# A change to a kernel

A Trainium2 kernel in Tile for eight cores. Each change is traced through the code before it is run; then its result is given, and at the end why.

## The inputs

From the reference program:

~~~python
kernel_name = 'mk_flamingo_gated_d1_seqx_r8_f7473f'
~~~

The reference program's inputs, by name, type and shape, before any split over the cores:

~~~text
x: bfloat16 [8, 256, 128]
ctx_512: bfloat16 [8, 64, 64]
g_xattn: bfloat16 [1]
g_ffn: bfloat16 [1]
L0_xattn_Wk: bfloat16 [128, 128]
L0_xattn_bk: bfloat16 [128]
L0_xattn_Wq: bfloat16 [128, 128]
L0_xattn_bq: bfloat16 [128]
L0_xattn_Wv: bfloat16 [128, 128]
L0_xattn_bv: bfloat16 [128]
L0_xattn_Wck: bfloat16 [64, 128]
L0_xattn_bck: bfloat16 [128]
L0_xattn_Wcq: bfloat16 [128, 128]
L0_xattn_bcq: bfloat16 [128]
L0_xattn_Wcv: bfloat16 [64, 128]
L0_xattn_bcv: bfloat16 [128]
L0_xattn_Wp: bfloat16 [128, 128]
L0_xattn_bp: bfloat16 [128]
L0_ffn_Wr: bfloat16 [128, 8]
L0_ffn_br: bfloat16 [8]
L0_ffn_ln_g: bfloat16 [128]
L0_ffn_ln_b: bfloat16 [128]
L0_ffn_W1: bfloat16 [8, 128, 512]
L0_ffn_b1: bfloat16 [8, 512]
L0_ffn_W2: bfloat16 [8, 512, 128]
L0_ffn_b2: bfloat16 [8, 128]
~~~

## The kernel

This version passes the check below.

~~~python
import numpy as np
from concourse import bass, mybir
F32, F16, B16 = mybir.dt.float32, mybir.dt.float16, mybir.dt.bfloat16
AF, OP = mybir.ActivationFunctionType, mybir.AluOpType
EPS = 1e-5
EPS2 = EPS * EPS / (1.0 + EPS)
CLN = float((1.0 + EPS) ** -0.5)
SHIFT = 3.5
SCALE = float(1.0 / np.sqrt(8.0))
ET = mybir.EngineType
BRANCH = [ET.PE, ET.Activation, ET.DVE, ET.Pool, ET.SP]
ALL_OK = 128
DVE_EXPERTS = (1, 3, 5, 7)
def input_shard_spec():
    s = ("core_a", "core_b", "hbm")
    return {"x": (s, None, None), "ctx_512": (s, None, None)}
def kernel(tc, ins, outs):
    from contextlib import ExitStack
    nc = tc.nc
    V, S, G, T = nc.vector, nc.scalar, nc.gpsimd, nc.tensor
    out = outs[0]
    var = (np.arange(128) // 8) % 4
    cf = np.zeros((128, 32), np.float32)
    for j in range(4):
        cf[:, j] = var == j
    cf[:, 4] = (var == 0) | (var == 1)
    cf[:, 5] = (var == 2) | (var == 3)
    for r in range(4):
        for p in range(2):
            cf[:, 17 + 2 * r + p] = (np.arange(128) // 32 == r) & (var % 2 == p)
        cf[:, 25 + r] = np.arange(128) // 32 == r
    cf[:, 8:16] = np.arange(8)[None]
    cf[:, 16] = -SHIFT
    c16 = np.eye(128, dtype=np.float16)
    thr = np.empty((128, 2, 32), np.float32)
    for t in range(2):
        thr[:, t, 0:16] = (2.0**-15 * (np.arange(128) + 128 * t + 1))[:, None]
        thr[:, t, 16:32] = 2.0**-15 * 64
    thr_d = nc.inline_tensor(thr, name="thr")
    cf_d = nc.inline_tensor(cf, name="cf")
    id32_d = nc.inline_tensor(np.eye(128, dtype=np.float32), name="id32")
    c16_d = nc.inline_tensor(c16, name="c16")
    W = {k: ins["L0_xattn_" + k] for k in ("Wk", "Wq", "Wv", "Wck", "Wcq", "Wcv", "Wp")}
    bia = {k: ins["L0_xattn_" + k] for k in ("bk", "bq", "bv", "bck", "bcq", "bcv", "bp")}
    Fn = {k: ins["L0_ffn_" + k] for k in ("Wr", "br", "ln_g", "ln_b", "W1", "b1", "W2", "b2")}
    with ExitStack() as es:
        cp = es.enter_context(tc.sbuf_pool(name="const", bufs=1))
        wk = es.enter_context(tc.sbuf_pool(name="work", bufs=2))
        pp = es.enter_context(tc.sbuf_pool(name="probs", bufs=16))
        hp = es.enter_context(tc.sbuf_pool(name="hid", bufs=6))
        sl = es.enter_context(tc.sbuf_pool(name="slow", bufs=1))
        ps = es.enter_context(tc.psum_pool(name="ps", bufs=4))
        pa = es.enter_context(tc.psum_pool(name="pa", bufs=1))
        pe = es.enter_context(tc.psum_pool(name="pe", bufs=2))
        def load(eng, shape, dtype, src, name):
            t = cp.tile(shape, dtype, name=name)
            eng.dma_start(out=t[:], in_=src)
            return t
        SY = nc.sync
        rows = cp.tile([6, 128], B16, name="rows")
        rb = cp.tile([1, 384], B16, name="rb")
        def row(eng, i, n):
            eng.dma_start(out=rows[i : i + 1, :], in_=n[:].unsqueeze(0))
        ms = tc.manual_schedule()
        ms.__enter__()
        x_sb = load(SY, [128, 2, 128], B16, ins["x"][0].rearrange("(t p) c -> p t c", p=128), "x_sb")
        k16 = load(S, [128, 128], F16, c16_d[:, :], "k16")
        row(G, 0, bia["bq"])
        wkk = load(SY, [128, 128], B16, W["Wk"][:, :], "wk")
        cst = load(S, [128, 32], F32, cf_d[:, :], "cst")
        row(G, 1, bia["bk"])
        wq = load(SY, [128, 128], B16, W["Wq"][:, :], "wq")
        row(G, 2, bia["bcq"])
        half = cp.tile([128, 2], F32, name="half")
        V.memset(half[:, 0:1], -0.5)
        V.memset(half[:, 1:2], 0.5)
        zf = cp.tile([128, 512], F16, name="zf")
        V.memset(zf[:], 0.0)
        warm = cp.tile([1, 2], F32, name="warm")
        S.activation(warm[:, 0:1], zf[0:1, 0:1], AF.Exp)
        ctx = load(S, [64, 64], B16, ins["ctx_512"][0], "ctx")
        wcq = load(SY, [128, 128], B16, W["Wcq"][:, :], "wcq")
        wck = load(S, [64, 128], B16, W["Wck"][:, :], "wck")
        row(G, 3, bia["bck"])
        wv = load(SY, [128, 128], B16, W["Wv"][:, :], "wv")
        wcv = load(S, [64, 128], B16, W["Wcv"][:, :], "wcv")
        gg = cp.tile([128, 2], B16, name="gg")
        id16 = k16[:]
        onec = cp.tile([128, 1], F16, name="onec")
        V.memset(onec[:], 1.0)
        ones = cp.tile([1, 128], F16, name="ones")
        V.memset(ones[:], 1.0)
        va = cp.tile([128, 2, 16, 9], F16, name="va")
        V.memset(va[:], 1.0)
        vcx = cp.tile([128, 4, 2, 2, 9], F16, name="vcx")
        V.memset(vcx[:], 0.0)
        V.memset(vcx[0:64, :, :, 0, 8:9], 1.0)
        V.memset(vcx[64:128, :, :, 1, 8:9], 1.0)
        zrow = cp.tile([1, 32, 9], B16, name="zrow")
        V.memset(zrow[:], 0.0)
        V.memset(zrow[:, :, 8:9], 1e-30)
        zrow = zrow[:].rearrange("p h d -> p (h d)")
        def warmup(dst, n):
            for _ in range(n):
                T.matmul(dst, zf[:, 0:128], zf[:], start=True, stop=True, skip_group_check=True)
        f_ps = ps.tile([128, 512], F32, name="f_ps", tag="s")
        warmup(f_ps[:], 8)
        st = cp.tile([128, 2, 6], F32, name="st")
        mv = [cp.tile([128, 2], F32, name=f"mv{t}") for t in range(2)]
        rs = [cp.tile([128, 2], F32, name=f"rs{t}") for t in range(2)]
        xn = [cp.tile([128, 128], F16, name=f"xn{t}") for t in range(2)]
        xnT = cp.tile([128, 256], F16, name="xnT")
        for t in range(2):
            V.bn_stats(st[:, t, :], x_sb[:, t, :])
            V.bn_aggr(mv[t][:], st[:, t, :])
            V.tensor_scalar(rs[t][:, 1:2], mv[t][:, 1:2], EPS, None, OP.add)
            G.tensor_tensor(rs[t][:, 0:1], rs[t][:, 1:2], half[:, 0:1], OP.pow)
        rT_ps = pe.tile([128, 6], F32, name="rT_ps", tag="y")
        T.matmul(rT_ps[:, 0:4], rows[0:4, :], id16[0:4, 0:4], start=True, stop=True)
        rowsT = cp.tile([128, 6], F32, name="rowsT")
        S.copy(rowsT[:, 0:4], rT_ps[:, 0:4])
        qmb = cp.tile([128, 2, 4, 128], F16, name="qmb")
        qm = [qmb[:, t] for t in range(2)]
        kT = cp.tile([128, 128], F16, name="kT")
        km = [cp.tile([128, 4, 128], F16, name=f"km{t}") for t in range(2)]
        qcm = cp.tile([128, 2, 256], F16, name="qcm")
        kcm = cp.tile([128, 8, 64], F16, name="kcm")
        for t in range(2):
            V.tensor_scalar(xn[t][:], x_sb[:, t, :], mv[t][:, 0:1], rs[t][:, 0:1], OP.subtract, OP.mult)
        def xpose(t):
            xT_ps = ps.tile([128, 128], F32, name=f"xT_ps{t}", tag="s")
            T.matmul(xT_ps[:], xn[t][:], id16, start=True, stop=True)
            S.copy(xnT[:, t * 128 : t * 128 + 128], xT_ps[:])
        def proj_qk(t):
            c = slice(t * 128, t * 128 + 128)
            if t == 0:
                q_ps = ps.tile([128, 128], F32, name="q_ps", tag="s")[:]
                k_ps = ps.tile([128, 128], F32, name="k_ps", tag="s")[:]
            else:
                q_ps, k_ps = A[1][:, 0:128], A[1][:, 128:256]
            T.matmul(q_ps, wq[:], xnT[:, c], start=True, stop=True, skip_group_check=True)
            T.matmul(k_ps, wkk[:], xnT[:, c], start=True, stop=True, skip_group_check=True)
            if t == 0:
                S.activation(kT[:], k_ps, AF.Identity, bias=rowsT[:, 1:2])
            return q_ps, k_ps
        def kmask(t, k_ps):
            V.scalar_tensor_tensor(
                km[t][:], k_ps.unsqueeze(1).to_broadcast([128, 4, 128]), rowsT[:, 1:2],
                cst[:, 25:29].unsqueeze(2).to_broadcast([128, 4, 128]), OP.add, OP.mult,
            )
        def qmask(t, q_ps):
            V.scalar_tensor_tensor(
                qm[t], q_ps.unsqueeze(1).to_broadcast([128, 4, 128]), rowsT[:, 0:1],
                cst[:, 0:4].unsqueeze(2).to_broadcast([128, 4, 128]), OP.add, OP.mult,
            )
        A = [pa.tile([128, 512], F32, name=f"A{t}") for t in range(2)]
        Y = [a[:, 0:288].rearrange("p (h d) -> p h d", d=9) for a in A]
        X2 = [a[:, 256:384] for a in A]
        xpose(0)
        q0_ps, k0_ps = proj_qk(0)
        qmask(0, q0_ps)
        kmask(0, k0_ps)
        xpose(1)
        cT_ps = pe.tile([64, 64], F32, name="cT_ps", tag="y")
        T.matmul(cT_ps[:], ctx[:], id16[0:64, 0:64], start=True, stop=True)
        ctxT = cp.tile([64, 2, 64], B16, name="ctxT")
        S.copy(ctxT[:], cT_ps[:].unsqueeze(1).to_broadcast([64, 2, 64]))
        G.dma_start(out=rb[:, 0:128], in_=bia["bv"][:].unsqueeze(0))
        G.dma_start(out=gg[:, 0:1], in_=ins["g_xattn"][:].unsqueeze(0).to_broadcast([128, 1]))
        G.dma_start(out=rb[:, 128:256], in_=bia["bcv"][:].unsqueeze(0))
        G.dma_start(out=gg[:, 1:2], in_=ins["g_ffn"][:].unsqueeze(0).to_broadcast([128, 1]))
        G.dma_start(out=rb[:, 256:384], in_=bia["bp"][:].unsqueeze(0))
        pbm = cp.tile([128, 4, 8, 8], F16, name="pbm")
        G.memset(pbm[:], 0.0)
        row2 = cp.tile([2, 128], B16, name="row2")
        SY.dma_start(out=row2[0:1, :], in_=Fn["ln_g"][:].unsqueeze(0))
        SY.dma_start(out=row2[1:2, :], in_=Fn["ln_b"][:].unsqueeze(0))
        b2r = load(G, [8, 128], B16, Fn["b2"][:, :], "b2r")
        wp = load(SY, [128, 128], B16, W["Wp"][:, :], "wp")
        wr = load(SY, [128, 8], B16, Fn["Wr"][:, :], "wr")
        brb = load(SY, [128, 8], B16, Fn["br"][:].unsqueeze(0).to_broadcast([128, 8]), "brb")
        id32 = load(SY, [128, 128], F32, id32_d[:, :], "id32")
        thr_sb = load(SY, [128, 2, 32], F32, thr_d[:, :, :], "thr_sb")
        b1r = load(SY, [8, 512], B16, Fn["b1"][:, :], "b1r")
        w1 = cp.tile([128, 8, 512], B16, name="w1")
        w2 = cp.tile([128, 8, 4, 128], B16, name="w2")
        for a in range(0, 8, 4):
            SY.dma_start(out=w1[:, a : a + 4, :], in_=Fn["W1"][a : a + 4].rearrange("e d f -> d e f"))
            SY.dma_start(
                out=w2[:, a : a + 4, :, :], in_=Fn["W2"][a : a + 4].rearrange("e (p c) d -> p e c d", c=4)
            )
        def proj_kc():
            kc_ps = pe.tile([128, 64], F32, name="kc_ps", tag="y")
            T.matmul(kc_ps[:], wck[:], ctxT[:, 0, :], start=True, stop=True)
            V.scalar_tensor_tensor(
                kcm[:], kc_ps[:].unsqueeze(1).to_broadcast([128, 8, 64]), rowsT[:, 3:4],
                cst[:, 17:25].unsqueeze(2).to_broadcast([128, 8, 64]), OP.add, OP.mult,
            )
        def proj_qc():
            qc_ps = A[0][:, 0:256]
            T.matmul(qc_ps, wcq[:], xnT[:], start=True, stop=True)
            return qc_ps
        def qcmask(t, qc_ps):
            c = slice(t * 128, t * 128 + 128)
            V.scalar_tensor_tensor(
                qcm[:, :, c], qc_ps[:, c].unsqueeze(1).to_broadcast([128, 2, 128]), rowsT[:, 2:3],
                cst[:, 4:6].unsqueeze(2).to_broadcast([128, 2, 128]), OP.add, OP.mult,
            )
        def proj_v(kb):
            v_ps = pe.tile([128, 128], F32, name="v_ps", tag="y")
            T.matmul(v_ps[:], ones[:], rb[:, 0:128], start=True, stop=False)
            T.matmul(v_ps[:], xnT[:, kb * 128 : kb * 128 + 128], wv[:], start=False, stop=True)
            V.tensor_copy(va[:, kb, :, 0:8], v_ps[:].rearrange("p (h d) -> p h d", d=8))
        def proj_vc():
            vc_ps = pe.tile([128, 128], F32, name="vc_ps", tag="y")
            T.matmul(vc_ps[:], ones[:], rb[:, 128:256], start=True, stop=False)
            T.matmul(vc_ps[:], ctxT[:].rearrange("c a k -> c (a k)"), wcv[:], start=False, stop=True)
            vcv = vc_ps[:].rearrange("p (ra s d) -> p ra s d", s=2, d=8)
            for s in range(2):
                pr = slice(64 * s, 64 * s + 64)
                V.tensor_copy(vcx[pr, :, :, s, 0:8].rearrange("p r a d -> p (r a) d"), vcv[pr, :, s, :])
        def soft(s_ps):
            p = pp.tile([128, 512], F16, name="p", tag="p")
            S.activation(p[:], s_ps[:], AF.Exp, bias=cst[:, 16:17], scale=SCALE)
            return p
        def sp_first():
            banks = [ps.tile([128, 512], F32, name="s_ps", tag="s") for _ in LO]
            for s_ps in banks:
                warmup(s_ps[:], 1)
            for r, s_ps in zip(LO, banks):
                g = slice(32 * r, 32 * r + 32)
                T.matmul(s_ps[:], kT[g, :], qm[0][g, :, :].rearrange("p j q -> p (j q)"), start=True, stop=True)
            res = [soft(s_ps) for s_ps in banks]
            for p in res:
                diag(p)
            return res
        def sp(t, kb, rr, dummy=0):
            res = []
            for r in rr:
                s_ps = ps.tile([128, 512], F32, name="s_ps", tag="s")
                warmup(s_ps[:], dummy)
                T.matmul(s_ps[:], km[kb][:, r, :], qm[t].rearrange("p j q -> p (j q)"), start=True, stop=True)
                res.append(soft(s_ps))
            return res
        def cpr(t):
            res = []
            for rr in ((0, 1), (2, 3)):
                s_ps = ps.tile([128, 512], F32, name="s_ps", tag="s")
                for i, r in enumerate(rr):
                    T.matmul(
                        s_ps[:, 256 * i : 256 * i + 256],
                        kcm[:, 2 * r : 2 * r + 2, :].rearrange("p a k -> p (a k)"),
                        qcm[:, :, t * 128 : t * 128 + 128],
                        start=True, stop=True,
                    )
                p = pp.tile([128, 512], F16, name="p", tag="p")
                S.activation(p[:], s_ps[:], AF.Exp, bias=cst[:, 16:17], scale=SCALE)
                res.append(p)
            return res
        def yzero(t):
            T.matmul(A[t][:, 0:288], ones[:], zrow, start=True, stop=False, skip_group_check=True)
        def pv_self(t, kb, r, p):
            for j in range(4):
                T.matmul(
                    Y[t][:, 4 * r + j, :], p[:, j * 128 : j * 128 + 128], va[:, kb, 4 * r + j, :],
                    start=False, stop=False, skip_group_check=True,
                )
        def pv_cross(t, P):
            for r in range(4):
                for a in range(2):
                    i = 16 + 4 * r + 2 * a
                    o = 256 * (r % 2) + 128 * a
                    T.matmul(
                        Y[t][:, i : i + 2, :], P[r // 2][:, o : o + 128], vcx[:, r, a, :, :],
                        start=False, stop=False, skip_group_check=True,
                    )
        def ynorm_a(t):
            rz = wk.tile([128, 32], F32, name="rz")
            V.reciprocal(rz[:], Y[t][:, :, 8])
            return rz
        ok = cp.tile([128, 2, 32], F16, name="ok")
        def flag(t, rz):
            w = wk.tile([128, 32], F32, name="w")
            V.tensor_tensor(w[:], rz[:], thr_sb[:, t, :], OP.mult)
            V.scalar_tensor_tensor(ok[:, t, :], rz[:], 1.0 / 6e4, w[:], OP.is_ge, OP.is_gt)
        def ynorm_b(t, rz):
            yn = wk.tile([128, 2, 128], F16, name="yn")
            V.tensor_tensor(
                yn[:].rearrange("p s (h d) -> p (s h) d", d=8), Y[t][:, :, 0:8],
                rz[:].unsqueeze(2).to_broadcast([128, 32, 8]), OP.mult,
            )
            return yn
        kept = {}
        def keep(t, name, shape, dtype):
            if (t, name) not in kept:
                kept[t, name] = cp.tile(shape, dtype, name=f"{name}_{t}")
            return kept[t, name]
        def ytrans(t, yn):
            T.matmul(A[t][:, 0:128], yn[:, 0, :], id16, start=True, stop=False, skip_group_check=True)
            T.matmul(A[t][:, 0:128], yn[:, 1, :], id16, start=False, stop=False, skip_group_check=True)
            for lhsT, rhs in ((id16, x_sb[:, t, :]), (ones[:], bpt[:])):
                T.matmul(X2[t], lhsT, rhs, start=False, stop=False, skip_group_check=True)
            yT = keep(t, "yT", [128, 128], F16)
            if t == 0:
                V.tensor_scalar(yT[:], A[t][:, 0:128], th[:, 0:1], None, OP.mult)
            else:
                S.activation(yT[:], A[t][:, 0:128], AF.Copy, scale=th[:, 0:1])
            return yT
        def yproj(t, yT):
            T.matmul(X2[t], yT[:], wp[:], start=False, stop=False, skip_group_check=True)
        def norm_a(t):
            s6 = keep(t, "s6", [128, 6], F32)
            m2 = keep(t, "m2", [128, 2], F32)
            V.bn_stats(s6[:], X2[t])
            V.bn_aggr(m2[:], s6[:])
            ve = keep(t, "ve", [128, 2], F32)
            V.tensor_scalar(ve[:, 0:1], m2[:, 1:2], EPS2, None, OP.add)
            V.tensor_scalar(ve[:, 1:2], m2[:, 1:2], EPS, None, OP.add)
            r2 = keep(t, "r2", [128, 1], F32)
            r1 = keep(t, "r1", [128, 2], F32)
            G.tensor_tensor(r2[:], ve[:, 0:1], half[:, 0:1], OP.pow)
            G.tensor_tensor(r1[:, 0:1], ve[:, 1:2], half[:, 0:1], OP.pow)
            G.tensor_tensor(r1[:, 1:2], ve[:, 0:1], half[:, 1:2], OP.pow)
            rho = keep(t, "rho", [128, 1], F32)
            G.tensor_tensor(rho[:], r1[:, 0:1], r1[:, 1:2], OP.mult)
            return m2, r2, rho
        def zcalc(t, m2, r2):
            z = keep(t, "z", [128, 128], F32)
            V.tensor_scalar(z[:], X2[t], m2[:, 0:1], r2[:], OP.subtract, OP.mult)
            return z
        def zpose(t, z, z_ps=None):
            pool, tag = (ps, "s") if t == 0 else (pe, "y")
            z_ps = pool.tile([128, 136], F32, name="z_ps", tag=tag) if z_ps is None else z_ps
            T.transpose(z_ps[:, 0:128], z[:], id32[:])
            hT = keep(t, "hT", [128, 128], F16)
            zT = keep(t, "zT", [128, 128], F32)
            if t == 0:
                V.tensor_scalar(hT[:], z_ps[:, 0:128], lng[:], lnT[:, 1:2], OP.mult, OP.add)
            else:
                S.activation(hT[:], z_ps[:, 0:128], AF.Identity, bias=lnT[:, 1:2], scale=lng[:])
            S.copy(zT[:], z_ps[:, 0:128])
            return hT, z_ps, zT
        def zlog(z_ps, zT):
            lg_ps = z_ps[:, 128:136]
            T.matmul(lg_ps, zT[:], wr32[:], start=True, stop=True, skip_group_check=True)
            return lg_ps
        def route(t, lg_ps, rho):
            lg = keep(t, "lg", [128, 8], F32)
            V.scalar_tensor_tensor(lg[:], lg_ps, rho[:], brb[:], OP.mult, OP.add)
            mx = keep(t, "mx", [128, 8], F32)
            V.max(mx[:], lg[:])
            return lg, mx
        def route_i(t, lg, mx):
            ix = keep(t, "ix", [128, 8], mybir.dt.uint32)
            nm = keep(t, "nm", [128, 2], F32)
            V.tensor_scalar(nm[:, 0:1], mx[:, 0:1], -1.0, None, OP.mult)
            V.max_index(ix[:], mx[:], lg[:])
            ex = keep(t, "ex", [128, 8], F32)
            sm = keep(t, "sm", [128, 1], F32)
            S.activation(ex[:], lg[:], AF.Exp, bias=nm[:, 0:1], accum_out=sm[:])
            return ix, nm, sm
        def route_g(t, ix, nm, sm):
            V.tensor_copy(nm[:, 1:2], ix[:, 0:1])
            gt = keep(t, "gt", [128, 2], F32)
            V.reciprocal(gt[:, 0:1], sm[:])
            V.tensor_scalar(gt[:, 1:2], gt[:, 0:1], th[:, 1:2], None, OP.mult)
            gm = keep(t, "gm", [128, 8], F16)
            V.tensor_scalar(gm[:], cst[:, 8:16], nm[:, 1:2], gt[:, 1:2], OP.is_equal, OP.mult)
            return gm
        def bias2(t, gm):
            gT_ps = A[t][0:8, 128:256]
            T.matmul(gT_ps, gm[:], id16, start=False, stop=False, skip_group_check=True)
            gmT = wk.tile([8, 128], F16, name="gmT")
            S.copy(gmT[:], gT_ps)
            T.matmul(X2[t], gmT[:], b2c[:], start=False, stop=False, skip_group_check=True)
        U, H = {}, {}
        def up(t, e, hT):
            if (t, e) not in U:
                U[t, e] = ps.tile([128, 4, 128], F32, name="u", tag="s")
            u = U[t, e]
            for c in range(4):
                T.matmul(u[:, c, :], w1[:, e, c:512:4], hT[:], start=True, stop=True)
        def relu(t, e, cs=range(4)):
            u = U[t, e]
            if (t, e) not in H:
                H[t, e] = hp.tile([128, 4, 128], F16, name="h", tag="h")
            h = H[t, e]
            if e in DVE_EXPERTS:
                V.tensor_tensor(h[:], u[:], nb16[:, :, e].unsqueeze(2).to_broadcast([128, 4, 128]), OP.max)
            else:
                for c in cs:
                    S.activation(h[:, c, :], u[:, c, :], AF.Relu, bias=b1T[:, c, e : e + 1])
        def down(t, e, ye):
            h = H[t, e]
            for c in range(4):
                T.matmul(
                    ye[:, e % 4, :], h[:, c, :], w2[:, e, c, :], start=c == 0, stop=c == 3, skip_group_check=True
                )
        def gate_a(t, hf, ye, gm, eng=V):
            ym = wk.tile([128, 4, 128], F16, name="ym")
            eng.tensor_tensor(
                ym[:], ye[:], gm[:, 4 * hf : 4 * hf + 4].unsqueeze(2).to_broadcast([128, 4, 128]), OP.mult
            )
            return ym
        def gate_b(t, ym):
            for e in range(4):
                T.matmul(X2[t], id16, ym[:, e, :], start=False, stop=False, skip_group_check=True)
        def gate_c(t, ye, gm):
            for i in range(0, 4, 2):
                ym = wk.tile([128, 2, 128], F16, name="ymh")
                V.tensor_tensor(
                    ym[:], ye[:, i : i + 2, :], gm[:, 4 + i : 6 + i].unsqueeze(2).to_broadcast([128, 2, 128]), OP.mult
                )
                for e in range(2):
                    T.matmul(X2[t], id16, ym[:, e, :], start=False, stop=False, skip_group_check=True)
        def newye():
            return pe.tile([128, 4, 128], F32, name="ye", tag="y")
        def fin(t):
            ot = cp.tile([128, 128], B16, name=f"ot{t}")
            S.copy(ot[:], X2[t])
            return ot
        def diag(p):
            pv = p[:].rearrange("p (h q) -> p h q", h=4)
            G.affine_select(pv, pv, [[0, 4], [1, 128]], OP.is_ge, 0.0, base=0, channel_multiplier=-1)
        def slow():
            sa, sb, sc = (U[0, e][:].rearrange("p c q -> p (c q)") for e in (1, 2, 3))
            yf = sl.tile([128, 2, 2, 128], F16, name="yf")
            mask = sl.tile([128, 2, 256], F32, name="mask")
            V.memset(mask[:], 0.0)
            for t in range(2):
                G.affine_select(
                    mask[:, t, :], mask[:, t, :], [[-1, 256]], OP.is_ge, -1e30, base=128 * t, channel_multiplier=1
                )
            with tc.For_i(0, 2) as t:
                qs = sl.tile([128, 4, 128], F16, name="qs")
                V.tensor_copy(qs[:].unsqueeze(1), qmb[:, bass.ds(t, 1), :, :])
                qcs = sl.tile([128, 2, 128], F16, name="qcs")
                V.tensor_copy(qcs[:], qcm[:, :, bass.ds(t * 128, 128)])
                for r in range(4):
                    sm = sl.tile([128, 4, 256], F32, name="sm")
                    for jj, bank in enumerate((sa, sb)):
                        for j in range(2):
                            for kb in range(2):
                                o = 256 * j + 128 * kb
                                T.matmul(
                                    bank[:, o : o + 128], qs[:, 2 * jj + j, :], km[kb][:, r, :],
                                    start=True, stop=True, skip_group_check=True,
                                )
                        V.tensor_tensor(
                            sm[:, 2 * jj : 2 * jj + 2, :], bank.rearrange("p (j k) -> p j k", j=2),
                            mask[:, bass.ds(t, 1), :].to_broadcast([128, 2, 256]), OP.add,
                        )
                    for a in range(2):
                        T.matmul(
                            sa[:, 128 * a : 128 * a + 128], qcs[:, a, :],
                            kcm[:, 2 * r : 2 * r + 2, :].rearrange("p a k -> p (a k)"),
                            start=True, stop=True, skip_group_check=True,
                        )
                    cv = sa[:, 0:256].rearrange("p (j k) -> p j k", j=4)
                    m = sl.tile([128, 8], F32, name="m")
                    V.reduce_max(m[:, 0:4], sm[:], axis=mybir.AxisListType.X)
                    V.reduce_max(m[:, 4:8], cv, axis=mybir.AxisListType.X)
                    V.tensor_tensor(sm[:], sm[:], m[:, 0:4].unsqueeze(2).to_broadcast([128, 4, 256]), OP.subtract)
                    sx = sl.tile([128, 4, 64], F32, name="sx")
                    V.tensor_tensor(sx[:], cv, m[:, 4:8].unsqueeze(2).to_broadcast([128, 4, 64]), OP.subtract)
                    pw = sl.tile([128, 4, 256], F16, name="pw")
                    px = sl.tile([128, 4, 64], F16, name="px")
                    S.activation(pw[:], sm[:], AF.Exp, scale=SCALE)
                    S.activation(px[:], sx[:], AF.Exp, scale=SCALE)
                    y_ps = sc[:, 0:72].rearrange("p (h d) -> p h d", d=9)
                    T.matmul(sc[:, 0:72], ones[:], zrow[:, 0:72], start=True, stop=False, skip_group_check=True)
                    for kb in range(3):
                        n = 4 if kb < 2 else 2
                        for j in range(n):
                            src = (
                                pw[:, j, kb * 128 : kb * 128 + 128]
                                if kb < 2
                                else px[:, 2 * j : 2 * j + 2, :].rearrange("p a k -> p (a k)")
                            )
                            T.matmul(
                                sb[:, 128 * j : 128 * j + 128], src, id16, start=True, stop=True, skip_group_check=True
                            )
                        pt = sl.tile([128, 4, 128], F16, name="pt")
                        S.copy(pt[:, 0:n, :], sb[:, 0 : 128 * n].rearrange("p (j q) -> p j q", j=n))
                        for j in range(n):
                            dst, rhs = (
                                (y_ps[:, j, :], va[:, kb, 4 * r + j, :])
                                if kb < 2
                                else (y_ps[:, 4 + 2 * j : 6 + 2 * j, :], vcx[:, r, j, :, :])
                            )
                            T.matmul(dst, pt[:, j, :], rhs, start=False, stop=False, skip_group_check=True)
                    rx = sl.tile([128, 8], F32, name="rx")
                    V.reciprocal(rx[:], y_ps[:, :, 8])
                    for i in range(2):
                        V.tensor_tensor(
                            yf[:, bass.ds(t, 1), i, 32 * r : 32 * r + 32].rearrange("p o (h d) -> p (o h) d", d=8),
                            y_ps[:, 4 * i : 4 * i + 4, 0:8],
                            rx[:, 4 * i : 4 * i + 4].unsqueeze(2).to_broadcast([128, 4, 8]), OP.mult,
                        )
            for t in range(2):
                yproj(t, ytrans(t, yf[:, t]))
            n = norm_a(0)
            h0, *zz = zpose(0, zcalc(0, *n[:2]), sa[:, 0:136])
            route_i(0, *route(0, zlog(*zz), n[2]))
            for e in range(4):
                up(0, e, h0)
            relu(0, 0)
            relu(0, 1)
        LO, HI = (0, 1), (2, 3)
        P0 = sp_first()
        proj_kc()
        qc_ps = proj_qc()
        P0 += sp(0, 0, HI)
        qcmask(0, qc_ps)
        q1_ps, k1_ps = proj_qk(1)
        every = [cp.tile([128, 8, 128], B16, name=f"every{t}") for t in range(2)]
        qmask(1, q1_ps)
        kmask(1, k1_ps)
        for p in P0[2:]:
            diag(p)
        wr32 = cp.tile([128, 8], F32, name="wr32")
        G.tensor_copy(wr32[:], wr[:])
        C0 = cpr(0)
        qcmask(1, qc_ps)
        proj_v(0)
        proj_vc()
        th = cp.tile([128, 2], F32, name="th")
        S.activation(th[:], gg[:], AF.Tanh)
        bpt = cp.tile([1, 128], F16, name="bpt")
        V.tensor_scalar(bpt[:], rb[:, 256:384], th[0:1, 0:1], None, OP.mult)
        P11 = sp(1, 1, LO, dummy=1)
        yzero(0)
        for r in LO:
            pv_self(0, 0, r, P0[r])
        P11 += sp(1, 1, HI)
        for p in P11:
            diag(p)
        lnT = cp.tile([128, 2], F32, name="lnT")
        l_ps = pe.tile([128, 34], F32, name="l_ps", tag="y")
        ln_ps, b1_ps = l_ps[:, 0:2], l_ps[:, 2:34].rearrange("p (c e) -> p c e", c=4)
        T.matmul(ln_ps, row2[:], id16[0:2, 0:2], start=True, stop=True, skip_group_check=True)
        for c in range(4):
            T.matmul(b1_ps[:, c, :], b1r[:, c:512:4], id16[0:8, 0:8], start=True, stop=True, skip_group_check=True)
        for r in HI:
            pv_self(0, 0, r, P0[r])
        pv_cross(0, C0)
        P10 = sp(1, 0, LO)
        yzero(1)
        V.tensor_copy(lnT[:], ln_ps)
        b1T = cp.tile([128, 4, 8], F32, name="b1T")
        V.tensor_copy(b1T[:], b1_ps)
        rz0 = ynorm_a(0)
        yn0 = ynorm_b(0, rz0)
        nb16 = cp.tile([128, 4, 8], F16, name="nb16")
        V.tensor_scalar(nb16[:], b1T[:], -1.0, None, OP.mult)
        V.tensor_copy(pbm[:].rearrange("p c e k -> p c (e k)")[:, :, 0:64:9], b1T[:])
        lng = cp.tile([128, 1], F32, name="lng")
        V.tensor_scalar(lng[:], lnT[:, 0:1], CLN, None, OP.mult)
        proj_v(1)
        flag(0, rz0)
        yT0 = ytrans(0, yn0)
        P10 += sp(1, 0, HI[:1])
        yproj(0, yT0)
        n0 = norm_a(0)
        P10 += sp(1, 0, HI[1:])
        for r in LO:
            pv_self(1, 1, r, P11[r])
        C1 = cpr(1)
        cc = es.enter_context(
            tc.collective(replica_groups=[list(range(8))], shared_outs=[every[0][:], every[1][:]], sems=2)
        )
        for r in HI:
            pv_self(1, 1, r, P11[r])
        for r in LO:
            pv_self(1, 0, r, P10[r])
        b2f_ps = pe.tile([8, 192], F32, name="b2f_ps", tag="y")
        b2_ps, f_ps = b2f_ps[:, 0:128], b2f_ps[0:1, 128:192]
        T.matmul(b2_ps, id16[0:8, 0:8], b2r[:], start=True, stop=False, skip_group_check=True)
        def corr(es_):
            for e in es_:
                for c in range(4):
                    T.matmul(b2_ps, pbm[:, c, e, :], w2[:, e, c, :], start=False, stop=False, skip_group_check=True)
        corr(DVE_EXPERTS[:1])
        z0 = zcalc(0, *n0[:2])
        hT0, *zz = zpose(0, z0)
        for r in HI:
            pv_self(1, 0, r, P10[r])
        pv_cross(1, C1)
        rz1 = ynorm_a(1)
        corr(DVE_EXPERTS[1:2])
        up(0, 0, hT0)
        corr(DVE_EXPERTS[2:])
        yn1 = ynorm_b(1, rz1)
        flag(1, rz1)
        relu(0, 0, range(2))
        yT1 = ytrans(1, yn1)
        lg0 = zlog(*zz)
        T.matmul(f_ps, onec[:], ok[:].rearrange("p t h -> p (t h)"), start=False, stop=False, skip_group_check=True)
        up(0, 1, hT0)
        rt = route(0, lg0, n0[2])
        relu(0, 0, range(2, 4))
        fi = cp.tile([1, 1], mybir.dt.int32, name="fi")
        V.tensor_reduce(fi[:], f_ps, mybir.AxisListType.X, OP.min)
        yproj(1, yT1)
        ri = route_i(0, *rt)
        relu(0, 1)
        up(0, 2, hT0)
        up(0, 3, hT0)
        count = nc.values_load(fi[:], engines=BRANCH, min_val=0, max_val=128)
        with tc.If(count < ALL_OK, preferred_fallthrough_block=False):
            slow()
        n1 = norm_a(1)
        relu(0, 2)
        ye = newye()
        down(0, 0, ye)
        relu(0, 3)
        down(0, 1, ye)
        up(0, 4, hT0)
        relu(0, 4)
        z1 = zcalc(1, *n1[:2])
        up(0, 5, hT0)
        b2c = cp.tile([8, 128], F16, name="b2c")
        S.copy(b2c[:], b2_ps)
        gm0 = route_g(0, *ri)
        down(0, 2, ye)
        hT1, *zz = zpose(1, z1)
        down(0, 3, ye)
        relu(0, 5)
        up(0, 6, hT0)
        relu(0, 6)
        ym0 = gate_a(0, 0, ye, gm0)
        up(0, 7, hT0)
        lg1 = zlog(*zz)
        rt = route(1, lg1, n1[2])
        up(1, 0, hT1)
        relu(1, 0)
        ri = route_i(1, *rt)
        relu(0, 7)
        ye2 = newye()
        down(0, 4, ye2)
        down(0, 5, ye2)
        up(1, 1, hT1)
        relu(1, 1)
        gate_b(0, ym0)
        down(0, 6, ye2)
        up(1, 2, hT1)
        bias2(0, gm0)
        relu(1, 2)
        down(0, 7, ye2)
        ym0 = gate_a(0, 1, ye2, gm0)
        up(1, 3, hT1)
        ye = newye()
        down(1, 0, ye)
        relu(1, 3)
        up(1, 4, hT1)
        down(1, 1, ye)
        gm1 = route_g(1, *ri)
        gate_b(0, ym0)
        o0 = fin(0)
        cc.remote_dma_broadcast_einops(every[0][:], o0[:], remote_sem=cc.sems[0], repeat="R p f -> S p R f")
        relu(1, 4)
        up(1, 5, hT1)
        relu(1, 5)
        down(1, 2, ye)
        up(1, 6, hT1)
        down(1, 3, ye)
        ym2 = gate_a(1, 0, ye, gm1)
        bias2(1, gm1)
        relu(1, 6)
        up(1, 7, hT1)
        relu(1, 7)
        ye = newye()
        down(1, 4, ye)
        down(1, 5, ye)
        gate_b(1, ym2)
        down(1, 6, ye)
        down(1, 7, ye)
        gate_c(1, ye, gm1)
        o1 = fin(1)
        cc.remote_dma_broadcast_einops(every[1][:], o1[:], remote_sem=cc.sems[1], repeat="R p f -> S p R f")
        for t in range(2):
            cc.wait_inc(cc.sems[t], 16, acquire=[every[t][:]])
            SY.dma_start(
                out=out[:, t * 128 : t * 128 + 128, :].rearrange("r p c -> p r c"), in_=every[t][:]
            )
        ms.__exit__(None, None, None)
~~~

## The check

Each version is built for the chip and then run in the instruction-level simulator with its race detector on. The run must end, and the outputs must be finite and agree with the reference within bounds. A version can fail by a data race, a semaphore race, a deadlock, NaN or inf, wrong values, a read of memory that it has not written, or a refusal by the build. The simulator fills memory that was never written with NaN and refuses most reads of bytes that still belong to an earlier tile. Tile gives a tile its slot at its first write; tiles of one tag take their slots in the order in which the code first writes them, while other ready work may be reordered; a deadlock over slots is found when the kernel is built. The race detector takes semaphore waits and drains, with what follows from them, as order. Queue order serves between TensorE's matmuls and transposes, except in the row-tile case below; on another engine it does not order a compute instruction's write after an earlier compute instruction's read, whatever the distance. It also counts as data races, when nothing orders them, two engines on one PSUM bank and 32-partition quadrant, reads included; two matmuls from different row tiles of one tiling mode into one bank and quadrant; and two Pool instructions in which different Q7 cores both read or both write the same 16 partitions, the cores being counted from each operand's start partition. A wait on an engine's compute instruction covers its earlier compute instructions. Most reads of SBUF or PSUM bytes last written under another tensor's name are refused, padding included.

## Change 1, to the kernel above

~~~diff
--- before.py
+++ after.py
@@ -5,7 +5,7 @@
 EPS = 1e-5
 EPS2 = EPS * EPS / (1.0 + EPS)
 CLN = float((1.0 + EPS) ** -0.5)
-SHIFT = 3.5
+SHIFT = -16.0
 SCALE = float(1.0 / np.sqrt(8.0))
 ET = mybir.EngineType
 BRANCH = [ET.PE, ET.Activation, ET.DVE, ET.Pool, ET.SP]
~~~

### Trace

1. The diff has one hunk. `SHIFT` goes from 3.5 to -16.0. It enters through `cf[:, 16] = -SHIFT`, so column 16 of `cst` goes from -3.5 to +16.0. No shape, tag, bank, semaphore or index changes.

2. Readers of column 16 are the bias of `S.activation(p[:], s_ps[:], AF.Exp, bias=cst[:, 16:17], scale=SCALE)` in `soft` and the same call in `cpr`. The attention exponentials in `slow` use no bias: `S.activation(pw[:], sm[:], AF.Exp, scale=SCALE)`. The load of `cst` still precedes both readers, under the same name, with an fp32 [128,1] pointer operand. The instruction stream is unchanged, so a refusal or a slot deadlock at build has no new source.

3. Numbers in `soft`: `p` is F16, with largest finite value 65504, and ln 65504 is 11.09. The Skill's ScalarE page gives out = func(scale * in + bias), so p = exp(s/sqrt(8) + 16). At a scaled score of 0 this is 8.9e6. A finite result needs a scaled score below about -4.9. Queries and keys come from layer-normed rows and ordinary weights, and the passing shift of 3.5 keeps exponents moderate. Practically every element of the first tile therefore lies above 65504 and becomes inf in fp16.

4. First trip, t=0, kb=0, r=0: `soft` writes inf over `p`. `diag` replaces entries with key above query by 0.0 and leaves the rest inf. `pv_self` multiplies by `va`: column 8 is 1.0, so the sum is +inf, and the value columns mix inf of both signs and give NaN. In `pv_cross`, `vcx` holds zeros in the opposite half, so inf times 0 gives NaN in column 8 too.

5. Is this caught by the fallback? `ynorm_a` gives rz = 0 for inf and NaN for NaN. `flag` computes w = rz * thr, then `OP.is_ge` against 1/6e4: for rz = 0 that is 0, and 0 > 0 is false, so ok = 0. For NaN both comparisons are false. If the fp16 conversion were to saturate at 65504 instead, rz would be at most 1.527e-5, below 1.667e-5, and ok would again be 0. `f_ps` sums to 0, `fi` is 0, inside `min_val=0, max_val=128`, and `count < ALL_OK` takes `slow()`.

6. Does `slow` clear the damage? Its inputs `qmb`, `km`, `qcm`, `kcm`, `va`, `vcx` lie upstream of the exponential and are finite. It subtracts row maxima, so `pw` and `px` are at most 1. `sa`, `sb`, `sc` are rewritten with start=True or after a `zrow` start. `ytrans` begins with start=True on bank A[t]; the Skill's PSUM page says such a matmul clears the whole bank's bits, so the later writes to `X2` overwrite the NaN rather than add.

7. Residues: `slow` redoes `norm_a(0)`, `zpose`, `route`, `route_i`, `up` for experts 0 to 3 and `relu` for 0 and 1, in the same kept tiles. `n1` is computed after the branch. `b2_ps` comes from weights only. So the final outputs could be finite and near the reference; wrong values are not indicated.

8. What happens before the branch? `yn0` is formed from NaN and 0 times inf, `yT0`, `yproj(0, yT0)`, `norm_a(0)`, `z0`, `hT0`, `lg0`, `mx` and the exponential in `route_i` all run on NaN. These are unconditional lines; nothing guards them. `V.max_index` searches NaN rows. The check counts NaN or inf as a failure, and the inf in `p` arises at the first `soft`, long before `slow`. Whether the simulator tolerates non-finite intermediates that are later overwritten is not printed; the stated finiteness of outputs alone would be satisfied.

9. Is any race newly live? The body of `slow` now executes: PE, Vector and Scalar alternate on `sa`, `sb`, `sc`, with waits generated from the tile accesses, and the two `affine_select` calls write different halves of `mask` with each Q7 core on its own partitions. No unordered pair shows.

10. Weighing: overflow of `p` to inf, and NaN in the attention sums, is certain on every schedule and comes first. The recovery through `slow` is complete on paper, so a pass remains possible if only outputs are inspected. The forecast is non-finite values on the way.

Verdict before the run: it produces NaN or inf (chance of passing: 40 in 100).

### Result

The version produced NaN or inf.

~~~text
concourse.bass_interp.WorkerFailure: Worker process crashed during simulation: 1 (exit code 1), 2 (exit code 1), 3 (exit code 1), 4 (exit code 1), 5 (exit code 1), 6 (exit code 1), 7 (exit code 1), 8 (exit code 1)
Worker 1 raised bass_rust.NonfiniteError: p_260 has 65457 nonfinite elements, 99.87945556640625%
(The other workers' errors are in this exception's `raised`, and on stderr.)
~~~

## Why change 1 failed

Another version passed the same check. Against the failing version:

~~~diff
--- before.py
+++ after.py
@@ -5,7 +5,7 @@
 EPS = 1e-5
 EPS2 = EPS * EPS / (1.0 + EPS)
 CLN = float((1.0 + EPS) ** -0.5)
-SHIFT = -16.0
+SHIFT = 4.0
 SCALE = float(1.0 / np.sqrt(8.0))
 ET = mybir.EngineType
 BRANCH = [ET.PE, ET.Activation, ET.DVE, ET.Pool, ET.SP]
~~~

`cf[:, 16] = -SHIFT` becomes +16.0 and reaches `S.activation(p[:], s_ps[:], AF.Exp, bias=cst[:, 16:17], scale=SCALE)` in `soft` and `cpr`. The Trainium skill's ScalarE page gives func(scale * in + bias), so each element is exp(score/sqrt(8) + 16). `p` is F16, largest finite value 65504, whose logarithm is 11.09, so every scaled score above about -4.9 overflows. The message names `p_260` with 65457 nonfinite elements, 99.88% of its 128 x 512 = 65536; 79 stayed finite. Which call wrote that tile is not printed; likely the first `soft` in `sp_first`.

The rule that decides is in the message: the simulator can stop at a nonfinite tile, not only at a nonfinite output.

`SHIFT = 4.0` makes the bias -4.0, so only a scaled score above 15.09 overflows. That cures the cause and lies near the passing 3.5, whose -3.5 kept the same lines finite.

By the code, the flag would fall to 0 and `slow()` would recompute attention with row maxima, from operands upstream of the exponential; this recovery was not run.

On a chip the printed code points to recovery through `slow()`, with no harm shown by code or message, so only the checker objects.

The trace in hindsight. The forecast was right, by the right cause. Step 3 decided it: 16 + 0 gives 8.9e6 against 65504, with the threshold at -4.9; both recount correctly, and the message's 99.88% bears out "Practically every element".

Step 8 left open "Whether the simulator tolerates non-finite intermediates"; the result settles it for this `p` tile: it does not, and the run ended there. Step 3's score range rested on a guess about the weights, which the count confirms for the tile named.

Steps 5 to 7 on the fallback were not reached by the run. Step 5's saturated sum recounts: 1/65504 is 1.527e-5, below 1.667e-5.

Step 4 is too broad in one point: after `diag` query 0 keeps only key 0, so no signs mix in its value columns; nothing turned on it.

To carry over. When a constant inside an exponential written to fp16 changes, compare the largest exponent with 11.09 at the tile itself; a later fallback that recomputes the result does not help where the simulator stops at the nonfinite tile first.
